# A change to a kernel

A Trainium2 kernel in raw Bass. Each change is traced through the code before it is run; then its result is given, and at the end why.

## The inputs

From the reference program:

~~~python
kernel_name = 'mk_conv_seq_d4_conv_nhwc768_r4_d43897'
~~~

The reference program's inputs, by name, type and shape:

~~~text
x: float32 [4, 16, 16, 192]
L0_conv_norm1_scale: float32 [192]
L0_conv_norm1_bias: float32 [192]
L0_conv_qkv_w: float32 [192, 576]
L0_conv_qkv_b: float32 [576]
L0_conv_rel_pos_h: float32 [27, 16]
L0_conv_rel_pos_w: float32 [27, 16]
L0_conv_proj_w: float32 [192, 192]
L0_conv_proj_b: float32 [192]
L0_conv_norm2_scale: float32 [192]
L0_conv_norm2_bias: float32 [192]
L0_conv_fc1_w: float32 [192, 768]
L0_conv_fc1_b: float32 [768]
L0_conv_fc2_w: float32 [768, 192]
L0_conv_fc2_b: float32 [192]
L1_conv_w1: float32 [8, 24, 24, 2]
L1_conv_b1: float32 [8, 24, 2]
L1_conv_w2: float32 [8, 24, 24, 2]
L1_conv_b2: float32 [8, 24, 2]
L2_conv_ln1_w: float32 [192]
L2_conv_ln1_b: float32 [192]
L2_conv_qkv_w: float32 [192, 576]
L2_conv_qkv_b: float32 [576]
L2_conv_proj_w: float32 [192, 192]
L2_conv_proj_b: float32 [192]
L2_conv_rel_pos_h: float32 [27, 16]
L2_conv_rel_pos_w: float32 [27, 16]
L2_conv_ln2_w: float32 [192]
L2_conv_ln2_b: float32 [192]
L2_conv_fc1_w: float32 [192, 768]
L2_conv_fc1_b: float32 [768]
L2_conv_fc2_w: float32 [768, 192]
L2_conv_fc2_b: float32 [192]
L3_conv_w1: float32 [2, 8, 24, 24]
L3_conv_b1: float32 [2, 8, 24]
L3_conv_w2: float32 [2, 8, 24, 24]
L3_conv_b2: float32 [2, 8, 24]
~~~

## The kernel

This version passes the check below. Parts that the changes do not touch are left out, as marked.

~~~python
from contextlib import ExitStack
import numpy as np
import concourse.bass as bass
from concourse import mybir
F32 = mybir.dt.float32
ALU = mybir.AluOpType
ACT = mybir.ActivationFunctionType
AX = mybir.AxisListType.X
IMAGES, SIDE, CH = 4, 16, 192
WIN = 14
EDGE = SIDE - WIN
PLACES = SIDE * SIDE
TOKENS = IMAGES * PLACES
TILES = TOKENS // 128
HALF = CH // 2
HEADS, HD = 12, 16
QUADS = HEADS // 4
GROUP = HALF // HD
HID = 4 * CH
HID_TILES = HID // 128
CODES = 2 * IMAGES
BIAS_ROW = 4 * HD
CODE_ROW = BIAS_ROW + 2 * WIN
AUG = CODE_ROW + CODES
PAD_RIGHT = WIN * (WIN - EDGE)
PAD_LOW = PAD_RIGHT + EDGE * (WIN - EDGE)
KEYS = TOKENS + PAD_RIGHT + PAD_LOW
HW_ROWS = WIN // 2
HALF_WIN = HW_ROWS * WIN
MAIN = IMAGES * WIN * WIN
RIGHT = IMAGES * WIN * EDGE
LOW = IMAGES * EDGE * SIDE
BIG = 1e30
HALF_COLS = SIDE // 2 + 1
MODES = SIDE * HALF_COLS
MCHUNK = MODES // 2
LAMBDA = 0.01
EPS = (1e-6, 1e-5)
def _places():
    h, w = np.divmod(np.arange(PLACES), SIDE)
    return h, w
# ... lines 42 to 62 left out
def _query_codes():
    out = np.zeros((CODES, TOKENS), np.float32)
    for b in range(IMAGES):
        out[b, MAIN + b * WIN * EDGE:MAIN + (b + 1) * WIN * EDGE] = 1.0
        for r in range(EDGE):
            at = MAIN + RIGHT + (EDGE * b + r) * SIDE
            out[b, at:at + WIN] = 1.0
            out[IMAGES + b, at + WIN:at + SIDE] = 1.0
    return out
# ... lines 72 to 99 left out
PROJ = []
# ... lines 101 to 103 left out
PROJ += [("v", 0, 0, "act"), ("v", 1, 0, "dve"), ("v", 2, 0, "act"), ("v", 3, 0, "dve"), ("v", 4, 0, "dve")]
def taken_out(j):
    who = PROJ[j][3]
    return who, sum(p[3] == who for p in PROJ[:j + 1])
def job(kind, group, part):
    return [p[:3] for p in PROJ].index((kind, group, part))
UNITS = [(IMAGES + s, 4 * q + n) for q in range(QUADS) for s in range(2) for n in range(4)]
UNITS += [(b, h) for b in range(IMAGES) for h in range(HEADS)]
N_UNITS = len(UNITS)
S_RING = 4
TURN_RING = 3
P_RING = 4
T_RING = 7
TURN_LAG = 3
PV_LAG = 6
def o_job(u):
    b, h = UNITS[u]
    return (0 if b >= IMAGES else b + 1) * QUADS + h // 4
LAST = [max(u // 4 for u in range(N_UNITS) if o_job(u) == j) for j in range((IMAGES + 1) * QUADS)]
def turned_by(u):
    return ("dve", (u + 3) // 3) if u % 3 == 0 else ("act", u - u // 3)
class Named:
    pass
def build(nc, t, out):
    ctx = ExitStack()
    with ctx:
        def sb(name, shape):
            return ctx.enter_context(nc.sbuf_tensor(name, shape, F32))
        def sem(name):
            return ctx.enter_context(nc.semaphore(name))
        m = Named()
        m.bank = [ctx.enter_context(nc.psum_tensor(f"bank{i}", [128, 512], F32)) for i in range(8)]
        m.qaug = sb("qaug", [128, HEADS, TOKENS])
# ... lines 137 to 142 left out
        m.qW = m.norm_q[0:HALF, :].rearrange("p (a n) -> p a n", a=2)
# ... lines 144 to 152 left out
        m.qb4 = sb("qb4", [HALF, 2, 2])
# ... lines 154 to 156 left out
        def carve(base, at, rows, *dims):
            n = int(np.prod(dims))
            view = base[0:rows, at:at + n]
            names = "abcde"[:len(dims)]
            if len(dims) > 1:
                view = view.rearrange(f"p ({' '.join(names)}) -> p {' '.join(names)}",
                                      **{k: d for k, d in zip(names, dims)})
            return view, at + n
        m.qT, at = carve(arena, 0, HALF, 2, TOKENS)
        m.kT, at = carve(arena, at, HALF, 2, KEYS)
        m.relhT, at = carve(arena, at, GROUP * WIN, 2, TOKENS)
        m.relwT, at = carve(arena, at, GROUP * WIN, 2, TOKENS)
        m.oT, at = carve(arena, 0, 128, QUADS, TOKENS)
        m.hidT, _ = carve(arena, at, 128, HID_TILES, TOKENS)
        m.xf, at = carve(arena, 0, HALF, 2, 2, IMAGES * MODES)
# ... lines 172 to 179 left out
        m.ak, at = carve(arena, at, HALF, 2, IMAGES * MODES)
        qflat = m.qaug[:, :, :].rearrange("p a b -> p (a b)")
        m.o1n, at = carve(qflat, 0, HALF, 2, 2, IMAGES * MODES)
        m.o2k, at = carve(qflat, at, HALF, 2, IMAGES * MODES)
# ... lines 184 to 192 left out
        ATT = ("vecs", "qkv", "rel", "cols", "rows", "proj", "fc1", "fc2")
# ... lines 194 to 203 left out
        f3.b = sb("f3_b", [HALF, 2, 2, 2])
        x_loaded = [sem(f"x_loaded{b}") for b in range(IMAGES)]
        ident_loaded = sem("ident_loaded")
        aug_rows_loaded = sem("aug_rows_loaded")
        spectral_loaded = sem("spectral_loaded")
        spare_set = sem("spare_set")
        v_zeroed, q_zeroed = sem("v_zeroed"), sem("q_zeroed")
        o1_ones_set = sem("o1_ones_set")
        space_back_loaded = sem("space_back_loaded")
        weights_mixed = sem("weights_mixed")
        stored = sem("stored")
        def stage(name, takers="act dve"):
            s = Named()
            s.pe = sem(f"{name}_pe")
            s.act = sem(f"{name}_act") if "act" in takers else None
            s.dve = sem(f"{name}_dve") if "dve" in takers else None
            return s
        def attention_sems(l):
            s = Named()
            s.loaded = {n: sem(f"{n}{l}_loaded") for n in ("vecs", "qkv", "rel", "late")}
            s.proj_in, s.out_proj = stage(f"proj_in{l}"), stage(f"out_proj{l}", "dve")
            s.fc1, s.fc2 = stage(f"fc1{l}", "act"), stage(f"fc2{l}", "dve")
            s.ln = []
            for k in range(2):
                n = stage(f"ln{l}_{k}")
                n.stats, n.mean, n.var, n.std, n.rstd, n.done = (sem(f"ln{l}_{k}_{q}") for q in ("stats", "mean", "var", "std", "rstd", "done"))
                s.ln.append(n)
            s.qb_scaled, s.kpad_set, s.bias_added = sem(f"qb_scaled{l}"), sem(f"kpad_set{l}"), sem(f"bias_added{l}")
            s.q_ordered, s.y_ordered = sem(f"q_ordered{l}"), sem(f"y_ordered{l}")
            s.aug = [sem(f"aug{l}_{q}") for q in range(QUADS)]
            s.scores, s.max, s.probs = sem(f"scores{l}"), sem(f"max{l}"), sem(f"probs{l}")
            s.recip, s.normed, s.pv, s.oT_out = sem(f"recip{l}"), sem(f"normed{l}"), sem(f"pv{l}"), sem(f"oT_out{l}")
            s.turn = stage(f"turn{l}")
            return s
        A = [attention_sems(0), attention_sems(1)]
        S1 = Named()
        S1.fwd, S1.mlp1 = stage("s1_fwd"), stage("s1_mlp1")
        S1.mlp2, S1.inv = stage("s1_mlp2", "dve"), stage("s1_inv", "dve")
        S1.clipped = sem("s1_clipped")
        S3 = Named()
        S3.fwd, S3.flip, S3.chan, S3.mlp1 = stage("s3_fwd"), stage("s3_flip"), stage("s3_chan"), stage("s3_mlp1")
        S3.o2k, S3.o2nk = stage("s3_o2k", "act"), stage("s3_o2nk", "dve")
        S3.back, S3.inv = stage("s3_back"), stage("s3_inv", "dve")
        S3.mixed, S3.ef, S3.s, S3.clipped = sem("s3_mixed"), sem("s3_ef"), sem("s3_s"), sem("s3_clipped")
        S3.shrunk, S3.hef, S3.hs = sem("s3_shrunk"), sem("s3_hef"), sem("s3_hs")
        def raster(ap):
            return ap.rearrange("k (b r w) -> k b r w", b=IMAGES, r=SIDE)
        def main(ap):
            return ap[:, 0:MAIN].rearrange("k (b r w) -> k b r w", b=IMAGES, r=WIN)
        def right(ap):
            return ap[:, MAIN:MAIN + RIGHT].rearrange("k (b r w) -> k b r w", b=IMAGES, r=WIN)
        def low(ap):
            return ap[:, MAIN + RIGHT:TOKENS].rearrange("k (b r w) -> k b r w", b=IMAGES, r=EDGE)
        def to_window_order(copy, dst, src, lo, hi):
            top = min(hi, WIN)
            copy(main(dst)[:, :, lo:top], src[:, :, 0:top - lo, 0:WIN])
            last = copy(right(dst)[:, :, lo:top], src[:, :, 0:top - lo, WIN:SIDE])
            return copy(low(dst), src[:, :, top - lo:hi - lo, :]) if hi > WIN else last
        def to_window_columns(copy, dst, src, lo, hi):
            left = min(hi, WIN)
            copy(main(dst)[:, :, :, lo:left], src[:, :, 0:WIN, 0:left - lo])
            if hi > WIN:
                copy(right(dst), src[:, :, 0:WIN, left - lo:hi - lo])
            return copy(low(dst)[:, :, :, lo:hi], src[:, :, WIN:SIDE, :])
        def window(ap, s):
            return raster(ap)[:, :, 0:WIN, WIN:SIDE] if s == 0 else raster(ap)[:, :, WIN:SIDE, :]
        EDGE_TOKENS = (RIGHT, LOW)
        EDGE_AT = (MAIN, MAIN + RIGHT)
        EDGE_PADS = ((TOKENS, PAD_RIGHT), (TOKENS + PAD_RIGHT, PAD_LOW))
        def turned_size(u):
            b = UNITS[u][0]
            return (HALF_WIN, 4 * HALF_WIN) if b < IMAGES else (EDGE_TOKENS[b - IMAGES], EDGE_TOKENS[b - IMAGES])
        def wait_for(eng, st, who, n):
            eng.wait_ge(st.act if who == "act" else st.dve, n)
        KEY_PIECES = (((0, 0, 3), (1, 4, 5)), ((1, 6, 7), (2, 8, 11)))
        AUG_LANDED = [16 * (3 * 4 + sum(p[0] == quad for g in KEY_PIECES for p in g)) for quad in range(QUADS)]
        block = ctx.enter_context(nc.Block())
        @block.sync
        def _(sp):
            x_dram = t["x"].rearrange("b h w c -> b (h w) c").rearrange("b (t p) c -> b p t c", p=128)
            for b in range(IMAGES):
                sp.dma_start(m.x[:, b], x_dram[b]).then_inc(x_loaded[b], 16)
            sp.dma_start(c["ident"][:, :], t["ident"]).then_inc(ident_loaded, 16)
            def load(l, name, s):
                sp.dma_start(w[l][name][:], t[f"{name}{l}"]).then_inc(s, 16)
            for name in ("vecs", "qkv", "rel"):
                load(0, name, A[0].loaded[name])
            sp.dma_start(m.kaug[BIAS_ROW:AUG], t["key_rows"].unsqueeze(1).broadcast_to([AUG - BIAS_ROW, QUADS, KEYS]))\
              .then_inc(aug_rows_loaded, 16)
            sp.dma_start(m.qaug[CODE_ROW:AUG], t["query_codes"].unsqueeze(1).broadcast_to([CODES, HEADS, TOKENS]))\
              .then_inc(aug_rows_loaded, 16)
            sp.wait_ge(q_zeroed, 1)
            for name in ("rows", "cols", "proj", "fc1", "fc2"):
                load(0, name, A[0].loaded["late"])
            sp.dma_start(f1.w1[:, 0:2], t["f1_w1"]).then_inc(spectral_loaded, 16)
            sp.dma_start(f1.w2[:, 0:2], t["f1_w2"]).then_inc(spectral_loaded, 16)
            sp.dma_start(f1.b1[:], t["f1_b1"]).then_inc(spectral_loaded, 16)
            sp.dma_start(f3.w[:], t["f3_w"]).then_inc(spectral_loaded, 16)
            sp.dma_start(f3.b[:], t["f3_b"]).then_inc(spectral_loaded, 16)
            for name in ("space_fwd", "flip", "inverse", "chan_fwd", "chan_back"):
                sp.dma_start(c[name][:], t[name]).then_inc(spectral_loaded, 16)
            load(1, "vecs", A[1].loaded["vecs"])
            load(1, "rel", A[1].loaded["rel"])
            load(1, "cols", A[1].loaded["late"])
            for l in range(2):
                s = A[l]
                if l == 1:
                    sp.wait_ge(A[0].proj_in.pe, len(PROJ))
                    load(1, "qkv", s.loaded["qkv"])
                    sp.wait_ge(A[0].out_proj.pe, IMAGES)
                    load(1, "proj", s.loaded["late"])
                    sp.wait_ge(A[0].bias_added, 2 * IMAGES)
                    load(1, "rows", s.loaded["late"])
                    sp.wait_ge(A[0].fc1.pe, 2 * HID_TILES)
                    load(1, "fc1", s.loaded["late"])
                    sp.wait_ge(A[0].fc2.pe, IMAGES)
                    load(1, "fc2", s.loaded["late"])
                for g in range(2):
                    for kind in ("q", "k", "rel_h", "rel_w"):
                        if kind == "q":
                            sp.wait_ge(s.q_ordered, g + 1)
                        else:
                            wait_for(sp, s.proj_in, *taken_out(job(kind, g, 1)))
                        if kind == "k":
                            sp.wait_ge(s.kpad_set, g + 1)
                            for quad, first, last in KEY_PIECES[g]:
                                sp.dma_start(m.kaug[HD * (first % 4):HD * (last % 4 + 1), quad, :],
                                             m.kT[HD * (first % GROUP):HD * (last % GROUP + 1), g]).then_inc(s.aug[quad], 16)
                            continue
                        for n in range(GROUP):
                            head = GROUP * g + n
                            if kind == "q":
                                lo = HD * (head % 4)
                                sp.dma_start(m.qaug[lo:lo + HD, head, :], m.qW[HD * n:HD * (n + 1), g]).then_inc(s.aug[head // 4], 16)
                            else:
                                lo, src = (BIAS_ROW, m.relhT) if kind == "rel_h" else (BIAS_ROW + WIN, m.relwT)
                                sp.dma_start(m.qaug[lo:lo + WIN, head, :], src[n:GROUP * WIN:GROUP, g]).then_inc(s.aug[head // 4], 16)
                if l == 1:
                    sp.wait_ge(S1.inv.pe, IMAGES)
                    sp.dma_start(c["space_back"][:], t["space_back"]).then_inc(space_back_loaded, 16)
            out_dram = out.rearrange("b h w c -> b (h w) c").rearrange("b (t p) c -> b p t c", p=128)
            for b in range(IMAGES):
                sp.wait_ge(S3.inv.dve, b + 1)
                sp.dma_start(out_dram[b], m.xb[:, b]).then_inc(stored, 16)
            sp.wait_ge(stored, 16 * IMAGES)
        @block.gpsimd
        def _(pool):
            pool.memset(m.qaug[0:BIAS_ROW], 0.0).then_inc(q_zeroed, 1)
            pool.memset(m.v[:], 0.0).then_inc(v_zeroed, 1)
            def attention(l, x_ready):
                s = A[l]
                pool.wait_ge(s.loaded["vecs"], 16)
                for g in range(2):
                    if l == 1 and g == 0:
                        pool.wait_ge(S1.inv.pe, IMAGES)
                        pool.wait_ge(S1.inv.dve, IMAGES)
                    pool.tensor_copy(m.kT[:, g, TOKENS:KEYS], w[l]["vecs"][:, 6 + g:7 + g].broadcast_to([HALF, KEYS - TOKENS]))\
                        .then_inc(s.kpad_set, 1)
                pool.wait_ge(s.ln[0].act, 2)
                pool.wait_ge(s.ln[0].dve, 2)
                for half in range(2):
                    to_window_order(pool.tensor_copy, m.yW[:, half], raster(m.yT[:, half]), 0, SIDE).then_inc(s.y_ordered, 1)
                for g in range(2):
                    wait_for(pool, s.proj_in, *taken_out(job("q", g, 1)))
                    to_window_order(pool.tensor_copy, m.qW[:, g], raster(m.qT[:, g]), 0, SIDE).then_inc(s.q_ordered, 1)
                pool.wait_ge(s.loaded["late"], 16 * 5)
                for b in range(IMAGES):
                    x_ready(pool, b)
                    pool.tensor_tensor(m.xb[:, b], m.x[:, b], w[l]["rows"][:, 0:1].broadcast_to([128, 2, CH]), ALU.add)\
                        .then_inc(s.bias_added, 1)
                for u in range(N_UNITS):
                    n, cols = turned_size(u)
                    pool.wait_ge(s.recip, u + 1)
                    p, by = m.probs[0:n, u % P_RING, 0:cols], m.recip[0:n, u % P_RING]
                    if UNITS[u][0] < IMAGES:
                        p = p.rearrange("k (a n) -> k a n", a=2)
                        pool.tensor_tensor(p, p, by.unsqueeze(2).broadcast_to([n, 2, cols // 2]), ALU.mult).then_inc(s.normed, 1)
                    else:
                        pool.tensor_scalar(p, p, by[:, 0:1], None, ALU.mult).then_inc(s.normed, 1)
                for b in range(IMAGES):
                    pool.wait_ge(s.out_proj.dve, b + 1)
                    pool.tensor_tensor(m.xb[:, b], m.x[:, b], w[l]["rows"][:, 1:2].broadcast_to([128, 2, CH]), ALU.add)\
                        .then_inc(s.bias_added, 1)
            attention(0, lambda eng, b: eng.wait_ge(x_loaded[b], 16))
            pool.wait_ge(spectral_loaded, 16 * 10)
            pool.tensor_scalar(f1.w1[:, 2], f1.w1[:, 1], -1.0, None, ALU.mult).then_inc(weights_mixed, 1)
            pool.tensor_scalar(f1.w2[0:HALF, 2], f1.w2[0:HALF, 1], -1.0, None, ALU.mult).then_inc(weights_mixed, 1)
            pool.tensor_tensor(f3.mixw[:, :, 0], f3.w[:, :, 0], f3.w[:, :, 1], ALU.add).then_inc(weights_mixed, 1)
            pool.tensor_tensor(f3.mixw[:, :, 1], f3.w[:, :, 0], f3.w[:, :, 1], ALU.subtract).then_inc(weights_mixed, 1)
            pool.wait_ge(weights_mixed, 4)
            pool.tensor_scalar(f3.mixw[:], f3.mixw[:], 0.5, None, ALU.mult).then_inc(weights_mixed, 1)
            attention(1, lambda eng, b: eng.wait_ge(S1.inv.dve, b + 1))
        @block.tensor
        def _(pe):
            mm = nc.tensor.matmul
            def turn_norm(ln, bank0, g):
                for i in range(4):
                    pe.wait_ge(ln.done, 4 * g + i + 1)
                    for half in range(2):
                        last = nc.tensor.transpose(m.bank[bank0 + 2 * g + half][0:HALF, 128 * i:128 * (i + 1)],
                                                   m.xn[:, 4 * g + i, HALF * half:HALF * (half + 1)], c["ident"][:])
                        if i == 3:
                            last.then_inc(ln.pe, 1)
            def out_project(s, wl, b):
                pe.wait_ge(s.oT_out, QUADS * (b + 2))
                for tile in range(2):
                    for quad in range(QUADS):
                        at = PLACES * b + 128 * tile
                        last = mm(m.bank[b][:, CH * tile:CH * (tile + 1)], m.oT[:, quad, at:at + 128], wl["proj"][:, quad],
                                  start=quad == 0, stop=quad == QUADS - 1)
                last.then_inc(s.out_proj.pe, 1)
            def attention(l):
# ... lines 416 to 420 left out
                pe.wait_ge(s.loaded["rel"], 16)
                for j, (kind, g, part, _) in enumerate(PROJ):
                    if j >= 4:
                        wait_for(pe, s.proj_in, *taken_out(j - 4))
                    if j == 2:
                        turn_norm(s.ln[0], 0, 1)
# ... lines 427 to 429 left out
                    bank = m.bank[4 + j % 4]
                    if kind in "qk":
                        col = (0 if kind == "q" else CH) + HALF * g
                        for half in range(2):
                            last = mm(bank[0:HALF, :], wl["qkv"][:, half, col:col + HALF], m.yT[:, half, 512 * part:512 * (part + 1)],
                                      start=half == 0, stop=half == 1)
                    elif kind in ("rel_h", "rel_w"):
                        wait_for(pe, s.proj_in, *taken_out(job("q", g, 1)))
                        q = raster(m.qT[:, g])
                        for n in range(SIDE // 2):
                            at = SIDE // 2 * part + n
                            table = wl["rel"][:, 0 if kind == "rel_h" else 1, GROUP * (WIN - 1 - at % WIN):GROUP * (2 * WIN - 1 - at % WIN)]
                            last = mm(bank[0:GROUP * WIN, 64 * n:64 * (n + 1)], table, q[:, :, at, :] if kind == "rel_h" else q[:, :, :, at],
                                      start=True, stop=True)
                    else:
                        pe.wait_ge(s.y_ordered, 2)
                        for tile in range(2):
                            n = HALF_WIN if g < IMAGES else EDGE_TOKENS[tile]
                            at = HALF_WIN * (2 * g + tile) if g < IMAGES else EDGE_AT[tile]
                            for half in range(2):
                                last = mm(bank[0:n, CH * tile:CH * (tile + 1)], m.yW[:, half, at:at + n], wl["qkv"][:, half, 2 * CH:3 * CH],
                                          start=half == 0, stop=half == 1)
                    last.then_inc(s.proj_in.pe, 1)
                if l == 0:
                    pe.wait_ge(aug_rows_loaded, 16 * 2)
                for step in range(N_UNITS + PV_LAG):
                    if step < N_UNITS:
                        b, h = UNITS[step]
                        if step >= S_RING:
                            pe.wait_ge(s.probs, step - S_RING + 1)
                        if b == IMAGES and h % 4 == 0:
                            pe.wait_ge(s.aug[h // 4], AUG_LANDED[h // 4])
                        q, k = m.qaug[0:AUG, h], m.kaug[:, h // 4, 0:TOKENS]
                        bank = m.bank[step % S_RING]
                        if b < IMAGES:
                            keys = raster(k)[:, b, 0:WIN, 0:WIN]
                            for part in range(2):
                                at = HALF_WIN * (2 * b + part)
                                last = mm(bank[0:HALF_WIN, 2 * HALF_WIN * part:2 * HALF_WIN * (part + 1)], q[:, at:at + HALF_WIN], keys,
                                          start=True, stop=True)
                        else:
                            e = b - IMAGES
                            n, (pad_at, pads) = EDGE_TOKENS[e], EDGE_PADS[e]
                            asking = q[:, EDGE_AT[e]:EDGE_AT[e] + n]
                            mm(bank[0:n, 0:n], asking, window(k, e), start=True, stop=True)
                            last = mm(bank[0:n, n:n + pads], asking, m.kaug[:, h // 4, pad_at:pad_at + pads], start=True, stop=True)
                        last.then_inc(s.scores, 1)
                    if TURN_LAG <= step < N_UNITS + TURN_LAG:
                        u = step - TURN_LAG
                        b, h = UNITS[u]
                        if u == 0:
                            pe.wait_ge(s.proj_in.act, taken_out(job("v", 2, 0))[1])
                            pe.wait_ge(s.proj_in.dve, taken_out(job("v", 4, 0))[1])
                        pe.wait_ge(s.normed, u + 1)
                        if u >= TURN_RING:
                            wait_for(pe, s.turn, *turned_by(u - TURN_RING))
                        bank = m.bank[S_RING + u % TURN_RING]
                        if b < IMAGES:
                            for key in range(2):
                                for part in range(2):
                                    at = HALF_WIN * (2 * key + part)
                                    src = m.probs[0:HALF_WIN, u % P_RING, HALF_WIN * (2 * part + key):HALF_WIN * (2 * part + key + 1)]
                                    last = nc.tensor.transpose(bank[0:HALF_WIN, at:at + HALF_WIN], src, c["ident"][0:HALF_WIN, 0:HALF_WIN])
                        else:
                            n = EDGE_TOKENS[b - IMAGES]
# ... lines 495 to 586 left out
            def spectral3():
# ... lines 588 to 612 left out
                for j in range(8):
# ... lines 614 to 618 left out
                    o = m.bank[j % 4][0:HALF, 0:2 * MODES]
                    lo = slice(HALF * half, HALF * (half + 1))
                    mm(o, f3.mixw[:, 0, nk, lo], m.ak[:, half, cols], start=True, stop=False)
                    last = mm(o, f3.mixw[:, 0, 1 - nk, lo], m.an[:, half, cols], start=False, stop=True)
                    last.then_inc(S3.mlp1.pe, 1)
                for j in range(4):
                    half, g = divmod(j, 2)
                    pe.wait_ge(S3.mlp1.act, j + 1)
                    pe.wait_ge(S3.mlp1.dve, j + 1)
                    cols = slice(2 * MODES * g, 2 * MODES * (g + 1))
                    lo = slice(HALF * half, HALF * (half + 1))
                    o = m.bank[4 + j][0:HALF, 0:2 * MODES]
                    mm(o, f3.mixw[:, 1, 0, lo], m.o1n[0:HALF, half, 0, cols], start=True, stop=False)
                    last = mm(o, f3.mixw[:, 1, 1, lo], m.o1n[0:HALF, half, 1, cols], start=False, stop=True)
                    last.then_inc(S3.o2k.pe, 1)
                for j in range(4):
                    half, g = divmod(j, 2)
                    cols = slice(2 * MODES * g, 2 * MODES * (g + 1))
                    lo = slice(HALF * half, HALF * (half + 1))
                    o = m.bank[j][0:HALF, 0:2 * MODES]
                    mm(o, f3.mixw[:, 1, 0, lo], m.o1n[0:HALF, half, 1, cols], start=True, stop=False)
                    pe.wait_ge(S3.o2k.act, j + 1)
                    last = mm(o, f3.mixw[:, 1, 1, lo], m.o2k[:, half, cols], start=False, stop=True)
                    last.then_inc(S3.o2nk.pe, 1)
                for chunk in range(2):
# ... lines 644 to 666 left out
        def _(act):
            run = nc.scalar.activation
            def load_table(func):
                run(m.spare[:, 0:1], m.spare[:, 1:2], func)
            def root(ln, g):
                act.wait_ge(ln.var, g + 1)
                run(m.std[:, 4 * g:4 * g + 4], m.var[:, 4 * g:4 * g + 4], ACT.Sqrt).then_inc(ln.std, 1)
            def take_norm(wl, ln, bank0, col, g):
                act.wait_ge(ln.pe, 2 * g + 1)
                run(m.yT[:, 0, 512 * g:512 * (g + 1)], m.bank[bank0 + 2 * g][0:HALF, :], ACT.Identity,
                    scale=wl["vecs"][:, col:col + 1], bias=wl["vecs"][:, col + 2:col + 3]).then_inc(ln.act, 1)
            def attention(l):
                s, wl = A[l], w[l]
                load_table(ACT.Sqrt)
                for g in range(2):
                    root(s.ln[0], g)
                    act.wait_ge(s.loaded["vecs"], 16)
                    take_norm(wl, s.ln[0], 0, 0, g)
                act.wait_ge(s.qb_scaled, 1)
                act.wait_ge(s.loaded["late"], 16 * 5)
                for j, (kind, g, part, who) in enumerate(PROJ):
                    if who != "act":
                        continue
                    act.wait_ge(s.proj_in.pe, j + 1)
                    bank = m.bank[4 + j % 4]
                    if kind == "q":
                        ins = run(m.qT[:, g, 512 * part:512 * (part + 1)], bank[0:HALF, :], ACT.Identity, scale=HD ** -0.5,
                                  bias=m.qb4[:, l, g:g + 1])
                    elif kind == "rel_h":
                        ins = to_window_order(lambda dst, src: run(dst, src, ACT.Copy), m.relhT[:, g],
                                              bank[0:GROUP * WIN, :].rearrange("k (r b w) -> k b r w", r=8, b=IMAGES), 8 * part, 8 * part + 8)
                    else:
                        if l == 0 and g == 0:
                            act.wait_ge(v_zeroed, 1)
                        ins = run(m.v[0:HALF_WIN, 2 * g:2 * g + 2, :, 0:HD],
                                  bank[0:HALF_WIN, 0:2 * CH].rearrange("k (t h c) -> k t h c", t=2, c=HD), ACT.Copy)
                    ins.then_inc(s.proj_in.act, 1)
                load_table(ACT.Exp)
                for step in range(N_UNITS + PV_LAG + 1):
                    if step < N_UNITS:
                        b, h = UNITS[step]
                        act.wait_ge(s.max, step + 1)
                        if step >= P_RING:
                            act.wait_ge(s.turn.pe, step - P_RING + 1)
                        bank, slot = m.bank[step % S_RING], step % P_RING
                        if b < IMAGES:
                            for part in range(2):
                                cols = slice(2 * HALF_WIN * part, 2 * HALF_WIN * (part + 1))
                                ins = run(m.probs[0:HALF_WIN, slot, cols], bank[0:HALF_WIN, cols], ACT.Exp,
                                          bias=m.negmax[0:HALF_WIN, slot, part:part + 1], accum_out=m.sums[0:HALF_WIN, slot, part:part + 1])
                        else:
                            e = b - IMAGES
                            n, keys = EDGE_TOKENS[e], EDGE_TOKENS[e] + EDGE_PADS[e][1]
                            ins = run(m.probs[0:n, slot, 0:keys], bank[0:n, 0:keys], ACT.Exp, bias=m.negmax[0:n, slot, 0:1],
                                      accum_out=m.sums[0:n, slot, 0:1])
                        ins.then_inc(s.probs, 1)
                    if TURN_LAG <= step < N_UNITS + TURN_LAG and turned_by(step - TURN_LAG)[0] == "act":
                        u = step - TURN_LAG
                        act.wait_ge(s.turn.pe, u + 1)
                        if u >= T_RING:
                            act.wait_ge(s.pv, (u - T_RING) // 4 + 1)
                        n, cols = turned_size(u)
                        run(m.probsT[0:n, u % T_RING, 0:cols], m.bank[S_RING + u % TURN_RING][0:n, 0:cols], ACT.Copy).then_inc(s.turn.act, 1)
                    for j, burst in enumerate(LAST):
                        if step == 4 * burst + 3 + PV_LAG + 1:
                            act.wait_ge(s.pv, burst + 1)
                            bank, o = m.bank[7], m.oT[:, j % QUADS]
                            bias = wl["cols"][:, HID_TILES + j % QUADS:HID_TILES + j % QUADS + 1]
                            if j == 0:
                                act.wait_ge(s.aug[QUADS - 1], AUG_LANDED[QUADS - 1])
                            if j >= QUADS:
                                ins = run(raster(o)[:, j // QUADS - 1, 0:WIN, 0:WIN], bank[:, 0:2 * HALF_WIN].rearrange("k (r w) -> k r w", r=WIN),
                                          ACT.Identity, bias=bias)
                            else:
                                run(window(o, 0), bank[:, 0:RIGHT].rearrange("k (b r w) -> k b r w", b=IMAGES, r=WIN), ACT.Identity, bias=bias)
                                ins = run(window(o, 1), bank[:, RIGHT:RIGHT + LOW].rearrange("k (b r w) -> k b r w", b=IMAGES, r=EDGE),
                                          ACT.Identity, bias=bias)
                            ins.then_inc(s.oT_out, 1)
                load_table(ACT.Sqrt)
                root(s.ln[1], 0)
                take_norm(wl, s.ln[1], 4, 10, 0)
                root(s.ln[1], 1)
                load_table(ACT.Gelu)
                for j in range(2 * HID_TILES):
                    g, hid = divmod(j, HID_TILES)
                    if j == 2:
                        take_norm(wl, s.ln[1], 4, 10, 1)
                    act.wait_ge(s.fc1.pe, j + 1)
                    run(m.hidT[:, hid, 512 * g:512 * (g + 1)], m.bank[j % 4][:, :], ACT.Gelu, bias=wl["cols"][:, hid:hid + 1])\
                        .then_inc(s.fc1.act, 1)
            def spectral1():
                for j in range(0, 8, 2):
                    b, half = divmod(j, 2)
                    act.wait_ge(S1.fwd.pe, j + 1)
                    run(m.xf[:, half, :, MODES * b:MODES * (b + 1)], m.bank[j % 4][0:HALF, 0:2 * MODES].rearrange("k (a n) -> k a n", a=2),
                        ACT.Copy, scale=1.0 / SIDE).then_inc(S1.fwd.act, 1)
                for j in range(0, 8, 2):
                    g, half = j // 4, j // 2 % 2
                    act.wait_ge(S1.mlp1.pe, j + 1)
                    run(m.o1[0:HALF, half, 0, 2 * MODES * g:2 * MODES * (g + 1)], m.bank[4 + j % 4][0:HALF, 0:2 * MODES], ACT.Relu,
                        bias=f1.b1[:, 0, half:half + 1]).then_inc(S1.mlp1.act, 1)
            def spectral3():
                for b in range(0, IMAGES, 2):
                    act.wait_ge(S3.flip.pe, b + 1)
                    run(m.an[:, :, MODES * b:MODES * (b + 1)], m.bank[4 + b][0:HALF, 0:2 * MODES].rearrange("k (a n) -> k a n", a=2), ACT.Copy)\
                        .then_inc(S3.flip.act, 1)
                for j in range(8):
                    mix, half = (3, 2, 0, 1)[j % 4], j // 4
                    if mix == 2:
                        continue
                    act.wait_ge(S3.fwd.pe, j + 1)
                    if mix == 3:
                        dst = m.hpart[0:HALF, half, 0:2 * MODES]
                        run(dst, m.bank[j % 4][0:HALF, 0:2 * MODES], ACT.Copy).then_inc(S3.fwd.act, 1)
                    else:
                        run(m.z[:, half, :, 2 * mix], m.bank[j % 4][0:HALF, 0:2 * MODES].rearrange("k (a n) -> k a n", a=2), ACT.Copy)\
                            .then_inc(S3.fwd.act, 1)
                for j in (0, 2):
                    act.wait_ge(S3.chan.pe, j + 1)
                    run(m.ak[:, j // 2, 0:2 * MODES], m.bank[4 + j][0:HALF, 0:2 * MODES], ACT.Copy).then_inc(S3.chan.act, 1)
                for j in range(0, 8, 2):
                    half, g = j // 4, j // 2 % 2
                    act.wait_ge(S3.mlp1.pe, j + 1)
                    run(m.o1n[0:HALF, half, 0, 2 * MODES * g:2 * MODES * (g + 1)], m.bank[j % 4][0:HALF, 0:2 * MODES], ACT.Relu,
                        bias=f3.b[:, 0, 0, half:half + 1]).then_inc(S3.mlp1.act, 1)
                for j in range(4):
                    half, g = divmod(j, 2)
                    act.wait_ge(S3.o2k.pe, j + 1)
                    run(m.o2k[:, half, 2 * MODES * g:2 * MODES * (g + 1)], m.bank[4 + j][0:HALF, 0:2 * MODES], ACT.Identity,
                        bias=f3.b[:, 1, 0, half:half + 1]).then_inc(S3.o2k.act, 1)
                for j in range(8):
                    chunk, mix = j // 4, (3, 2, 0, 1)[j % 4]
                    if mix == 2:
                        continue
                    act.wait_ge(S3.back.pe, j + 1)
                    bank = m.bank[4 + j % 4][0:MCHUNK, 0:2 * CH]
                    if mix == 3:
                        run(m.hpart[0:MCHUNK, chunk, :], bank, ACT.Copy).then_inc(S3.back.act, 1)
                    else:
                        run(m.gb[:, :, chunk, 2 * mix], bank.rearrange("k (a n) -> k a n", a=2), ACT.Copy).then_inc(S3.back.act, 1)
            act.wait_ge(spare_set, 1)
            attention(0)
# ... lines 809 to 812 left out
        def _(dve):
            def normalise(wl, ln, x_ready, eps, bank0, col):
                def take_norm(g):
                    dve.wait_ge(ln.pe, 2 * g + 2)
                    dve.tensor_scalar(m.yT[:, 1, 512 * g:512 * (g + 1)], m.bank[bank0 + 2 * g + 1][0:HALF, :],
                                      wl["vecs"][:, col + 1:col + 2], wl["vecs"][:, col + 3:col + 4], ALU.mult, ALU.add).then_inc(ln.dve, 1)
# ... lines 819 to 837 left out
            def attention(l, x_ready):
                s, wl = A[l], w[l]
                def first_input(b):
                    x_ready(b)
                    if b == 2:
                        dve.wait_ge(s.loaded["vecs"], 16)
                        dve.tensor_scalar(m.qb4[:, l], wl["vecs"][:, 4:6], HD ** -0.5, None, ALU.mult).then_inc(s.qb_scaled, 1)
                def add_output(b):
                    dve.wait_ge(s.out_proj.pe, b + 1)
                    dve.wait_ge(s.bias_added, b + 1)
                    dve.tensor_tensor(m.x[:, b], m.bank[b][:, 0:2 * CH].rearrange("k (t c) -> k t c", t=2), m.xb[:, b], ALU.add)\
                       .then_inc(s.out_proj.dve, 1)
                    dve.wait_ge(s.out_proj.dve, b + 1)
                normalise(wl, s.ln[0], first_input, EPS[l], 0, 0)
                for j, (kind, g, part, who) in enumerate(PROJ):
                    if who != "dve":
                        continue
                    dve.wait_ge(s.proj_in.pe, j + 1)
                    bank = m.bank[4 + j % 4]
                    if kind == "k":
# ... lines 858 to 866 left out
                    else:
                        for e in range(2):
                            n = EDGE_TOKENS[e]
                            ins = dve.tensor_copy(m.v[0:n, 2 * IMAGES + e, :, 0:HD],
                                                  bank[0:n, CH * e:CH * (e + 1)].rearrange("k (h c) -> k h c", c=HD))
                    ins.then_inc(s.proj_in.dve, 1)
                for step in range(N_UNITS + TURN_LAG):
                    if step < N_UNITS:
# ... lines 875 to 880 left out
                        else:
                            n, keys = EDGE_TOKENS[b - IMAGES], EDGE_TOKENS[b - IMAGES] + EDGE_PADS[b - IMAGES][1]
                            ins = dve.tensor_reduce(m.negmax[0:n, slot, 0:1], bank[0:n, 0:keys], AX, ALU.max, negate=True)
                        ins.then_inc(s.max, 1)
                    if 1 <= step < N_UNITS + 1:
                        u = step - 1
# ... lines 887 to 902 left out
            def spectral1():
                dve.memset(m.o1[HALF:HALF + 1, :, 0], 1.0).then_inc(o1_ones_set, 1)
                for j in range(1, 8, 2):
                    b, half = divmod(j, 2)
                    dve.wait_ge(S1.fwd.pe, j + 1)
                    dve.tensor_scalar(m.xf[:, half, :, MODES * b:MODES * (b + 1)],
                                      m.bank[j % 4][0:HALF, 0:2 * MODES].rearrange("k (a n) -> k a n", a=2),
                                      1.0 / SIDE, None, ALU.mult).then_inc(S1.fwd.dve, 1)
                for j in range(1, 8, 2):
                    g, half = j // 4, j // 2 % 2
# ... lines 913 to 923 left out
            def add_inverse(b):
                dve.wait_ge(S1.inv.pe, b + 1)
                dve.tensor_tensor(m.x[:, b], m.bank[4 + b][:, 0:2 * CH].rearrange("k (t c) -> k t c", t=2), m.x[:, b], ALU.add)\
                   .then_inc(S1.inv.dve, 1)
                dve.wait_ge(S1.inv.dve, b + 1)
            def unmix(dst, g, h, stage_sem):
                dve.tensor_tensor(dst(0, 1), g[0], h[1], ALU.add)
                dve.tensor_tensor(dst(1, 1), g[1], h[0], ALU.subtract)
                dve.tensor_tensor(dst(0, 3), g[0], h[1], ALU.subtract)
                dve.tensor_tensor(dst(1, 3), g[1], h[0], ALU.add).then_inc(stage_sem, 1)
            def spectral3():
                dve.wait_ge(A[1].fc2.dve, IMAGES)
# ... lines 936 to 989 left out
def _halves(v):
    return v.reshape(2, HALF).T
def _block_diagonal(blocks):
    n = blocks.shape[-1]
    out = np.zeros((HALF, 2, HALF), blocks.dtype)
    for i in range(8):
        lo = n * (i % 4)
        out[lo:lo + n, i // 4, lo:lo + n] = blocks[i]
    return out
# ... lines 999 to 1036 left out
def kernel(**inputs):
# ... lines 1038 to 1043 left out
    for name, a in laid.items():
        a = np.ascontiguousarray(a)
        arrays[f"in_{name}"] = a
        args[name] = nc.dram_tensor(f"in_{name}", a.shape, mybir.dt.from_np(a.dtype), kind="ExternalInput").ap()
    out = nc.dram_tensor("out", (IMAGES, SIDE, SIDE, CH), F32, kind="ExternalOutput").ap()
# ... lines 1049 to 1052 left out
~~~

## The check

Each version is built for the chip and then run in the instruction-level simulator with its race detector on. The run must end, and the outputs must be finite and agree with the reference within bounds. A version can fail by a data race, a semaphore race, a deadlock, NaN or inf, wrong values, a read of memory that it has not written, or a refusal by the build. The simulator fills memory that was never written with NaN and refuses most reads of bytes that still belong to an earlier tile.

## Change 1, to the kernel above

~~~diff
--- before.py
+++ after.py
@@ -229,7 +229,8 @@
                 n.stats, n.mean, n.var, n.std, n.rstd, n.done = (sem(f"ln{l}_{k}_{q}") for q in ("stats", "mean", "var", "std", "rstd", "done"))
                 s.ln.append(n)
             s.qb_scaled, s.kpad_set, s.bias_added = sem(f"qb_scaled{l}"), sem(f"kpad_set{l}"), sem(f"bias_added{l}")
-            s.q_ordered, s.y_ordered = sem(f"q_ordered{l}"), sem(f"y_ordered{l}")
+            s.y_ordered = sem(f"y_ordered{l}")
+            s.aug_bias = sem(f"aug_bias{l}")
             s.aug = [sem(f"aug{l}_{q}") for q in range(QUADS)]
             s.scores, s.max, s.probs = sem(f"scores{l}"), sem(f"max{l}"), sem(f"probs{l}")
             s.recip, s.normed, s.pv, s.oT_out = sem(f"recip{l}"), sem(f"normed{l}"), sem(f"pv{l}"), sem(f"oT_out{l}")
@@ -276,7 +277,7 @@
         def wait_for(eng, st, who, n):
             eng.wait_ge(st.act if who == "act" else st.dve, n)
         KEY_PIECES = (((0, 0, 3), (1, 4, 5)), ((1, 6, 7), (2, 8, 11)))
-        AUG_LANDED = [16 * (3 * 4 + sum(p[0] == quad for g in KEY_PIECES for p in g)) for quad in range(QUADS)]
+        AUG_LANDED = [16 * (4 + sum(p[0] == quad for g in KEY_PIECES for p in g)) for quad in range(QUADS)]
         block = ctx.enter_context(nc.Block())
         @block.sync
         def _(sp):
@@ -320,24 +321,22 @@
                     load(1, "fc2", s.loaded["late"])
                 for g in range(2):
                     for kind in ("q", "k", "rel_h", "rel_w"):
-                        if kind == "q":
-                            sp.wait_ge(s.q_ordered, g + 1)
-                        else:
-                            wait_for(sp, s.proj_in, *taken_out(job(kind, g, 1)))
+                        wait_for(sp, s.proj_in, *taken_out(job(kind, g, 1)))
                         if kind == "k":
                             sp.wait_ge(s.kpad_set, g + 1)
                             for quad, first, last in KEY_PIECES[g]:
                                 sp.dma_start(m.kaug[HD * (first % 4):HD * (last % 4 + 1), quad, :],
                                              m.kT[HD * (first % GROUP):HD * (last % GROUP + 1), g]).then_inc(s.aug[quad], 16)
                             continue
-                        for n in range(GROUP):
-                            head = GROUP * g + n
-                            if kind == "q":
+                        if kind == "q":
+                            for n in range(GROUP):
+                                head = GROUP * g + n
                                 lo = HD * (head % 4)
                                 sp.dma_start(m.qaug[lo:lo + HD, head, :], m.qW[HD * n:HD * (n + 1), g]).then_inc(s.aug[head // 4], 16)
-                            else:
-                                lo, src = (BIAS_ROW, m.relhT) if kind == "rel_h" else (BIAS_ROW + WIN, m.relwT)
-                                sp.dma_start(m.qaug[lo:lo + WIN, head, :], src[n:GROUP * WIN:GROUP, g]).then_inc(s.aug[head // 4], 16)
+                            continue
+                        lo, src = (BIAS_ROW, m.relhT) if kind == "rel_h" else (BIAS_ROW + WIN, m.relwT)
+                        sp.dma_start(m.qaug[lo:lo + WIN, GROUP * g:GROUP * (g + 1), :],
+                                     src[:, g]).then_inc(s.aug_bias, 16)
                 if l == 1:
                     sp.wait_ge(S1.inv.pe, IMAGES)
                     sp.dma_start(c["space_back"][:], t["space_back"]).then_inc(space_back_loaded, 16)
@@ -363,9 +362,6 @@
                 pool.wait_ge(s.ln[0].dve, 2)
                 for half in range(2):
                     to_window_order(pool.tensor_copy, m.yW[:, half], raster(m.yT[:, half]), 0, SIDE).then_inc(s.y_ordered, 1)
-                for g in range(2):
-                    wait_for(pool, s.proj_in, *taken_out(job("q", g, 1)))
-                    to_window_order(pool.tensor_copy, m.qW[:, g], raster(m.qT[:, g]), 0, SIDE).then_inc(s.q_ordered, 1)
                 pool.wait_ge(s.loaded["late"], 16 * 5)
                 for b in range(IMAGES):
                     x_ready(pool, b)
@@ -459,6 +455,7 @@
                             pe.wait_ge(s.probs, step - S_RING + 1)
                         if b == IMAGES and h % 4 == 0:
                             pe.wait_ge(s.aug[h // 4], AUG_LANDED[h // 4])
+                            pe.wait_ge(s.aug_bias, 16 * 2 * (1 if h // 4 == 0 else 2))
                         q, k = m.qaug[0:AUG, h], m.kaug[:, h // 4, 0:TOKENS]
                         bank = m.bank[step % S_RING]
                         if b < IMAGES:
@@ -690,8 +687,13 @@
                     act.wait_ge(s.proj_in.pe, j + 1)
                     bank = m.bank[4 + j % 4]
                     if kind == "q":
-                        ins = run(m.qT[:, g, 512 * part:512 * (part + 1)], bank[0:HALF, :], ACT.Identity, scale=HD ** -0.5,
-                                  bias=m.qb4[:, l, g:g + 1])
+                        def scaled(dst, src):
+                            return run(dst, src, ACT.Identity, scale=HD ** -0.5, bias=m.qb4[:, l, g:g + 1])
+                        scaled(m.qT[:, g, 512 * part:512 * (part + 1)], bank[0:HALF, :])
+                        two, src = slice(2 * part, 2 * part + 2), bank[0:HALF, :].rearrange("k (b r w) -> k b r w", b=2, r=SIDE)
+                        scaled(main(m.qW[:, g])[:, two], src[:, :, 0:WIN, 0:WIN])
+                        scaled(right(m.qW[:, g])[:, two], src[:, :, 0:WIN, WIN:SIDE])
+                        ins = scaled(low(m.qW[:, g])[:, two], src[:, :, WIN:SIDE, :])
                     elif kind == "rel_h":
                         ins = to_window_order(lambda dst, src: run(dst, src, ACT.Copy), m.relhT[:, g],
                                               bank[0:GROUP * WIN, :].rearrange("k (r b w) -> k b r w", r=8, b=IMAGES), 8 * part, 8 * part + 8)
@@ -733,6 +735,7 @@
                             bank, o = m.bank[7], m.oT[:, j % QUADS]
                             bias = wl["cols"][:, HID_TILES + j % QUADS:HID_TILES + j % QUADS + 1]
                             if j == 0:
+                                act.wait_ge(s.aug_bias, 16 * 4)
                                 act.wait_ge(s.aug[QUADS - 1], AUG_LANDED[QUADS - 1])
                             if j >= QUADS:
                                 ins = run(raster(o)[:, j // QUADS - 1, 0:WIN, 0:WIN], bank[:, 0:2 * HALF_WIN].rearrange("k (r w) -> k r w", r=WIN),
~~~

### Trace

1. The hunks in order.
 - Semaphores: `q_ordered` goes; `aug_bias` is added, one per layer.
 - `AUG_LANDED` falls from `3 * 4 + pieces` to `4 + pieces` DMAs per quad.
 - SP: the q wait becomes `proj_in`. Twelve rel DMAs per group become two, `m.qaug[lo:lo+WIN, 6 heads, :]` from `src[:, g]`, on `aug_bias`.
 - Pool: the two q reorder copies and their `proj_in` waits go.
 - PE: `pe.wait_ge(s.aug_bias, 16 * 2 * (1 if h // 4 == 0 else 2))` is added.
 - ACT: q jobs write `qT` and three slices of `qW` from banks 4 and 6.
 - ACT: `act.wait_ge(s.aug_bias, 16 * 4)` is added before the first `oT` write.

2. `q_ordered`: its increment on Pool and its wait on SP are both removed, and no printed use remains. Closed.

3. `AUG_LANDED` by hand. Quad 0 gets q for heads 0-3 (4 DMAs) and piece (0,0,3): 5 DMAs, 80. Quad 1 gets heads 4-7 and pieces (1,4,5), (1,6,7): 6 DMAs, 96. Quad 2 gets heads 8-11 and (2,8,11): 5 DMAs, 80. Group 0 holds heads 0-5 and group 1 heads 6-11, so every q DMA lands in the quad counted. Each wait is the full total of its semaphore, so no partial arrival can satisfy it.

4. The rel DMA's data. The old source for head n was rows n, n+6, ..., so row 6r+n holds offset r of head n. The new destination runs r = 0..13, then n = 0..5, then 1024 tokens; the source runs rows 0..83. Position (r, n) meets row 6r+n: (0,0) row 0, (7,3) row 45, (13,5) row 83. Both sides hold 84 × 1024 elements. On each side the partition is dim 0 alone, and the destination's head dim steps inside a row, which suits the rule that DMA takes partitions from dim 0. The shapes are [14, 6, 1024] and [84, 1024]. Does the builder accept different dim splits? The Trainium skill describes engine choice from each side's slowest dim separately (14 and 84 give k = 14), so differing dims are describable in hardware; the builder's own shape check is not shown and the question stays a residual risk.

5. ACT's q values. Part 0 covers images 0, 1: bank [96, 512] viewed as [96, 2, 16, 16]. `main(...)[:, 0:2]` is [96, 2, 14, 14], `right` is [96, 2, 14, 2], `low` is [96, 2, 2, 16]; each matches its source slice. Part 1 uses `two` = 2:4. 392 + 56 + 64 = 512 tokens, so both parts fill all 1024. Scale and bias are those of the `qT` write. ScalarE may read PSUM and write SBUF. The increment sits on the last of the four, and ScalarE's queue is strict FIFO; PE's reuse of the bank waits on it through `taken_out(j - 4)`.

6. Does the earlier `qW` write hit something in `norm_q`? Its declaration and most of `normalise` are left out, so whether `xn` shares it cannot be settled there. What ACT has waited for can be: before the job loop, `take_norm(..., 1)` waits `ln.pe >= 3`, posted by the half-0 transpose of tile 7. PE waited for `ln.done` 8 before that, and its earlier transposes complete in order. Only tile 7's half-1 transpose could still be reading. If `xn` filled `norm_q` from column 0, that read would be columns 1440-1535. A group 0 q job writes columns below 1024. A group 1 part 0 job writes 1024-1415, 1808-1863 and 1920-1983, clear of it. A job at j >= 2 has its matmul behind the transposes on PE. No overlap follows from printed lines under that layout.

7. SP's new q wait: `proj_in` for `job("q", g, 1)`, the same wait Pool made. ACT's increment now follows the `qW` writes, so the q DMA reads finished bytes. On Pool the removed waits were followed by `loaded["late"]`, `x_ready` and the `xb` add, whose operands `x` and `rows` carry those two waits. For layer 1, `qW` is rewritten after layer 0's q DMAs: PE waited for every quad's full `aug` total, and ACT consumed scores made from them. No cycle of waits appears.

8. ACT's wait `aug_bias >= 64` at j == 0: four DMAs, 64 in all, so it is exact.

9. PE's waits on `aug_bias`. SP issues in order: rel_h g0, rel_w g0, then (after q and k of group 1) rel_h g1, rel_w g1; each adds 16 to the same semaphore. Quads 1 and 2 wait for 64, the total. Quad 0 waits for 32, at step 0 where b == 4, h == 0, intending the two group 0 DMAs.

10. Can 32 be met by anything else? Between rel_w g0 and rel_h g1 SP waits only `proj_in` and `kpad_set`; nothing waits for the group 0 rel DMAs to land. PE reaches step 0 after issuing all projections, while SP may issue group 1 as the evacuations allow. Nothing makes PE pass its 32 before the group 1 DMAs start. The Trainium skill warns that with two DMAs in flight on one semaphore, a later DMA's early completions can fill the count, and on HWDGE the unused 16 - k increments are written at once. Here k = 14, so each group 1 DMA posts 2 immediately. For example 16 + 12 from group 0 plus 2 + 2 from group 1 make 32 with four engines of rel_w g0 still unlanded.

11. Does another wait close it? `aug[0] >= 80` counts q DMAs and piece (0,0,3), all issued before the group 0 rel DMAs; it says nothing of them. Issue order on SP's queue gives no completion order. `aug_rows_loaded` belongs to other rows. The 32 wait therefore remains one that different increments can meet, and the first score matmul may read `qaug` bias rows 64-91 of heads 0-3 before they land. The pattern is the same in layer 1.

12. Weighing. Numbers, shapes and ACT's reorder hold. The fault is the partial wait of 32 on a semaphore that four unordered DMAs raise to 64; the wait itself is ambiguous in program structure, and an actual stale read of `qaug` is only its possible consequence. A refusal of the differing DMA shapes would come earlier, but no line supports it. The forecast is a semaphore race at PE's quad 0 wait.

Verdict before the run: it fails with a semaphore race (chance of passing: 10 in 100).

### Result

The version failed with a semaphore race.

~~~text
SemaphoreRace: PE (I-685) waits for semaphore $149 aug_bias0 >= 32, which can be met by SP (I-93) (incremented it to 16), SP (I-95) (incremented it to 32) and also by SP (I-108) (incremented it to 48), SP (I-110) (incremented it to 64): on hardware the wait may pass after either.
~~~

## Trying a fix

Steps 9 to 11 found it: PE's `aug_bias0 >= 32` is meant for SP's I-93 and I-95, but I-108 and I-110, group 1's rel DMAs, raise $149 too. Each group needs its own total; `s.aug[0]` and `s.aug[1]` can carry them, since PE waits there in that order.

~~~diff
--- before.py
+++ after.py
@@ -231,5 +231,4 @@
             s.qb_scaled, s.kpad_set, s.bias_added = sem(f"qb_scaled{l}"), sem(f"kpad_set{l}"), sem(f"bias_added{l}")
             s.y_ordered = sem(f"y_ordered{l}")
-            s.aug_bias = sem(f"aug_bias{l}")
             s.aug = [sem(f"aug{l}_{q}") for q in range(QUADS)]
             s.scores, s.max, s.probs = sem(f"scores{l}"), sem(f"max{l}"), sem(f"probs{l}")
@@ -278,5 +277,5 @@
             eng.wait_ge(st.act if who == "act" else st.dve, n)
         KEY_PIECES = (((0, 0, 3), (1, 4, 5)), ((1, 6, 7), (2, 8, 11)))
-        AUG_LANDED = [16 * (4 + sum(p[0] == quad for g in KEY_PIECES for p in g)) for quad in range(QUADS)]
+        AUG_LANDED = [16 * (4 + (2 if quad < 2 else 0) + sum(p[0] == quad for g in KEY_PIECES for p in g)) for quad in range(QUADS)]
         block = ctx.enter_context(nc.Block())
         @block.sync
@@ -337,5 +336,5 @@
                         lo, src = (BIAS_ROW, m.relhT) if kind == "rel_h" else (BIAS_ROW + WIN, m.relwT)
                         sp.dma_start(m.qaug[lo:lo + WIN, GROUP * g:GROUP * (g + 1), :],
-                                     src[:, g]).then_inc(s.aug_bias, 16)
+                                     src[:, g]).then_inc(s.aug[g], 16)
                 if l == 1:
                     sp.wait_ge(S1.inv.pe, IMAGES)
@@ -456,5 +455,4 @@
                         if b == IMAGES and h % 4 == 0:
                             pe.wait_ge(s.aug[h // 4], AUG_LANDED[h // 4])
-                            pe.wait_ge(s.aug_bias, 16 * 2 * (1 if h // 4 == 0 else 2))
                         q, k = m.qaug[0:AUG, h], m.kaug[:, h // 4, 0:TOKENS]
                         bank = m.bank[step % S_RING]
@@ -736,5 +734,4 @@
                             bias = wl["cols"][:, HID_TILES + j % QUADS:HID_TILES + j % QUADS + 1]
                             if j == 0:
-                                act.wait_ge(s.aug_bias, 16 * 4)
                                 act.wait_ge(s.aug[QUADS - 1], AUG_LANDED[QUADS - 1])
                             if j >= QUADS:
~~~

The totals become 112, 128 and 80, each waited for in full. Quad 1's wait also covers group 1's rel rows for quad 2, and quad 0's covers heads 4 and 5. ACT's first `oT` write at step 14 follows quad 1 scores, likely through DVE's max, so both rel groups have landed. No semaphore is added. The remaining risk is a hidden race of ACT's earlier `qW` writes in `norm_q`, whose sharers are left out. Chance of passing: 85 in 100.

The patched version passed the check.

The patched version passed; by the recount above, every `s.aug` wait in it is a full total. It was not run on a chip. The patch cures the fault and adds no order between the rel DMAs. It keeps the merged DMAs and ACT's `qW` writes. ACT's direct wait on the rel DMAs is gone: their order before the first `oT` write now rests on PE's waits. It need not go through DVE's max: at step 14 ACT also waits for `s.turn.pe >= 11`, which PE reaches in its own step 13, after its quad 1 wait at step 8. The line that increments `s.turn.pe` is left out, so this chain is read from the printed waits and the loop.

## Why change 1 failed

The rule is in the message, and the Trainium skill's DMA page gives the mechanism: two DMAs in flight on one semaphore let the later one's early completions fill the count. In the passing kernel each rel DMA incremented `s.aug[head // 4]`, whose wait was the full total for the quad. By that page a chip could be harmed: the first matmul could read bias rows of `qaug` before they land (not run).

The trace in hindsight. The forecast was right. Step 10 decided it, by asking whether group 1 increments can meet the 32, and step 11 ruled out `aug[0]` as cover. Step 11 is loose in one place: the first score matmul reads `m.qaug[0:AUG, h]` of head 0 alone, and heads 1 to 3 are read by the matmuls after it. Step 4's doubt, whether the builder takes the differing DMA shapes, is settled: the program was built, and the patched version, which keeps these DMAs, passed. Step 6 rested on the left-out `norm_q` and `normalise` lines and said so; the patched version keeps ACT's `qW` writes, and the simulator raised nothing there. Step 11's layer 1 claim follows from the shared code, though the message names only `aug_bias0`.

To carry over. When a change moves several DMAs onto one semaphore, check every wait below the full total: unless the increments it does not count are ordered after that wait, or after the increments it does count, they can meet it before the intended bytes land.
